# A change to a kernel

A Trainium2 kernel in raw Bass. Each change is traced through the code before it is run; then its result is given, and at the end why.

## The inputs

From the reference program:

~~~python
kernel_name = 'mk_seq_preln_d2_jaxref_r4_36dde3'
~~~

The reference program's inputs, by name, type and shape:

~~~text
L0_attn_x: float32 [4, 1024, 256]
L0_attn_Wq: float32 [256, 1024]
L0_attn_Wk: float32 [256, 1024]
L0_attn_Wv: float32 [256, 1024]
L0_attn_Wbeta: float32 [256, 16]
L0_attn_b_beta: float32 [16]
L0_attn_Wout: float32 [1024, 256]
L0_ffn_Wr: float32 [256, 8]
L0_ffn_W1: float32 [8, 256, 1024]
L0_ffn_W2: float32 [8, 1024, 256]
L1_attn_q_w: float32 [16, 64, 256]
L1_attn_q_b: float32 [16, 1, 64]
L1_attn_k_w: float32 [16, 64, 256]
L1_attn_k_b: float32 [16, 1, 64]
L1_attn_v_w: float32 [16, 64, 256]
L1_attn_v_b: float32 [16, 1, 64]
L1_attn_l_w: float32 [256, 1024]
L1_attn_l_b: float32 [1, 256]
L1_ffn_gate_w: float32 [256, 8]
L1_ffn_gate_b: float32 [8]
L1_ffn_w1: float32 [8, 256, 1024]
L1_ffn_b1: float32 [8, 1024]
L1_ffn_w2: float32 [8, 1024, 256]
L1_ffn_b2: float32 [8, 256]
~~~

## The kernel

This version passes the check below. Parts that the changes do not touch are left out, as marked.

~~~python
import numpy as np
from contextlib import ExitStack
# ... lines 3 to 8 stand in the diff
ALU = mybir.AluOpType
ACT = mybir.ActivationFunctionType
AX = mybir.AxisListType
P = 128
B, S, D = 4, 1024, 256
H, DH = 16, 64
HP = H // 2
KD = D // P
C = 64
NCH = S // C
SUB = 16
LEVELS = 2
LN_EPS = 1e-5
NORM_EPS = 1e-12
SQ_EPS = NORM_EPS * NORM_EPS
C_ID = 0
C_ID2 = C_ID + P
# ... lines 26 to 31 left out
C_TRI = C_SAME + P
C_ONE = C_TRI + P
C_EXP = C_ONE + P
C_RANK = C_EXP + 8
C_ALL = C_RANK + 8
def shape_constants():
    c = np.zeros((P, C_ALL), np.float32)
    row = np.arange(P)[:, None]
    c[:, C_ID:C_ID + P] = row == np.arange(P)[None]
    s, t = row % C, np.arange(C)[None]
    c[:, C_ID2:C_ID2 + C] = s == t
    for l in range(LEVELS):
        size = SUB << l
        same = s // (2 * size) == t // (2 * size)
        c[:, C_LVL + l * C:C_LVL + (l + 1) * C] = same & (t // size % 2 == 1) & (s // size % 2 == 0)
    c[:, C_CAUSAL:C_CAUSAL + C] = -1.0 * (s <= t)
    c[:, C_OWN:C_OWN + C] = -1.0 * ((s // SUB == t // SUB) & (s < t))
    c[:, C_SEL:C_SEL + SUB] = row % SUB == np.arange(SUB)[None]
    c[:, C_BLK:C_BLK + C // SUB] = s // SUB == np.arange(C // SUB)[None]
    c[:, C_SAME:C_SAME + P] = row // SUB == np.arange(P)[None] // SUB
    c[:, C_TRI:C_TRI + P] = row <= np.arange(P)[None]
    c[:, C_ONE:C_ONE + P] = 1.0
    c[:, C_EXP:C_EXP + 8] = np.arange(8)[None]
    c[:, C_RANK:C_RANK + 8] = 8 - np.arange(8)[None]
    return c
# ... lines 57 to 63 stand in the diff
    nc.all_engine_barrier()
class Counts:
    def __init__(self, eng, name, n=3):
        self.eng, self.regs = eng, [eng.alloc_register(f"{name}_count{i}") for i in range(n)]
    def __call__(self, *values):
        for reg, value in zip(self.regs, values):
            self.eng.reg_mov(reg, value)
        return self.regs[:len(values)]
def delta_layer(nc, consts, x, Wq, Wk, Wv, Wbeta, b_beta, Wout, x1):
    held = []
    with ExitStack() as ctx:
        def sb(name, shape, dt=F32):
            return ctx.enter_context(nc.sbuf_tensor("dl_" + name, shape, dt))
        def sem(name):
            held.append(nc.alloc_semaphore(name="dl_" + name))
            return held[-1]
        bank = [ctx.enter_context(nc.psum_tensor(f"dl_bank{i}", [P, 512], F32)) for i in range(8)]
        BG, BP, BSP, BX, BTX, BXT = (0, 1), (2, 3), (4, 5), (0, 1), (2, 3), (4, 5)
        BXN, BBETA, BK, BV, BQ, BKT = 7, 7, (6, 7), (6, 7), (6, 7), (6, 7)
        BR, BU, BO, BN, BY = (6, 7), (6, 7), 6, 7, 6
        cst = sb("cst", [P, C_TRI])
        wq, wk, wv = (sb(n, [P, KD, H * DH]) for n in ("wq", "wk", "wv"))
        wout = sb("wout", [P, HP, D])
        wbeta = sb("wbeta", [P, KD, H])
        bbeta = sb("bbeta", [P, HP])
        x_ln = sb("x_ln", [P, 2, D])
        x_res = sb("x_res", [P, 2, D])
        y = sb("y", [P, 2, D])
        bn = sb("bn", [P, 2, 6])
        mv = sb("mv", [P, 2, 2])
        std = sb("std", [P, 2])
        eps = sb("eps", [P, 1])
        rstd = sb("rstd", [P, 2])
        xn = sb("xn", [P, 2, D])
        xc = sb("xc", [P, 2, KD, P])
        z = sb("z", [P, B, HP])
        ez = sb("ez", [P, B, HP])
        ez1 = sb("ez1", [P, B, HP])
        beta = sb("beta", [P, B, HP])
        sq = sb("sq", [P, 2, HP, DH])
        ss = sb("ss", [P, B, HP])
        ssc = sb("ssc", [P, B, HP])
        kn = sb("kn", [P, B, HP])
        rkn = sb("rkn", [P, B, HP])
        K = sb("K", [P, B, HP, DH])
        V = sb("V", [P, B, HP, DH])
        QT = sb("QT", [P, HP, B, C])
        KT = sb("KT", [P, B, HP, C])
        PT = sb("PT", [P, B, HP, C])
# ... lines 113 to 117 left out
        part = sb("part", [P, SUB, 2 * HP, SUB])
# ... lines 119 to 122 left out
        X = sb("X", [P, 2, HP, C])
        N = sb("N", [P, B, HP, DH])
        R = sb("R", [P, B, HP, DH])
        U = sb("U", [P, B, HP, DH])
        OT = sb("OT", [P, HP, B, C])
        weights, state0 = sem("weights"), sem("state0")
        x_in, r_in, stored = ([sem(f"{n}{u}") for u in range(2)] for n in ("x_in", "r_in", "stored"))
        stats, moments, std_ok, rstd_ok, xn_ok, xt_ps, xc_ok = map(
            sem, ("stats", "moments", "std_ok", "rstd_ok", "xn_ok", "xt_ps", "xc_ok"))
        beta_ps, z_ok, ez_ok, ez1_ok, beta_ok = map(sem, ("beta_ps", "z_ok", "ez_ok", "ez1_ok", "beta_ok"))
        k_ps, sq_ok, ss_ok, ssc_ok, kn_ok, rkn_ok, k_ok = map(
            sem, ("k_ps", "sq_ok", "ss_ok", "ssc_ok", "kn_ok", "rkn_ok", "k_ok"))
        v_ps, v_ok, q_ps, q_ok, kt_ps, kt_ok = map(sem, ("v_ps", "v_ok", "q_ps", "q_ok", "kt_ps", "kt_ok"))
        g_ps, g_ok, p_ps, p_ok, bt_ok = map(sem, ("g_ps", "g_ok", "p_ps", "p_ok", "bt_ok"))
        gm_ok, own_ok, spread_ok, coef_ps, coef_ok, column, ts_ok, tn_ps, tn_ok = map(
            sem, ("gm_ok", "own_ok", "spread_ok", "coef_ps", "coef_ok", "column", "ts_ok", "tn_ps", "tn_ok"))
        x_ps, xx_ok, tx_ps, t_ok, xt2_ps, tt_ok = map(sem, ("x_ps", "xx_ok", "tx_ps", "t_ok", "xt2_ps", "tt_ok"))
        r_ps, r_ok, u_ps, u_ok, o_ps, o_ok, n_ps, n_ok = map(
            sem, ("r_ps", "r_ok", "u_ps", "u_ok", "o_ps", "o_ok", "n_ps", "n_ok"))
        y_ps, y_ok = sem("y_ps"), sem("y_ok")
        start_counts(nc, held)
        ident = cst[:, C_ID:C_ID + P]
# ... lines 145 to 151 left out
        def over_pairs(m):
            return m.unsqueeze(1).broadcast_to([P, HP, C])
# ... lines 154 to 165 left out
        def last(c, u):
# ... lines 167 to 177 left out
        def _(sp):
            def load(dst, c, u, done):
                for h in range(2):
                    sp.dma_start(dst[C * h:C * h + C, u], x[2 * u + h, bass.ts(c, C), :]).then_inc(done[u], 16)
            load(x_ln, 0, 0, x_in)
            load(x_ln, 0, 1, x_in)
            sp.dma_start(cst[:], consts[:, 0:C_TRI]).then_inc(weights, 16)
            sp.dma_start(wk[:], Wk.rearrange("(k p) n -> p k n", p=P)).then_inc(weights, 16)
            sp.dma_start(wbeta[:], Wbeta.rearrange("(k p) n -> p k n", p=P)).then_inc(weights, 16)
            for h in range(2):
                sp.dma_start(bbeta[C * h:C * h + C, :], b_beta.rearrange("(a h) -> h a", h=2)[h:h + 1, :]
                             .broadcast_to([C, HP]), allow_slow_non_contiguous=True).then_inc(weights, 16)
            sp.dma_start(wv[:], Wv.rearrange("(k p) n -> p k n", p=P)).then_inc(weights, 16)
            sp.dma_start(wq[:], Wq.rearrange("(k p) n -> p k n", p=P)).then_inc(weights, 16)
            sp.dma_start(wout[:], Wout.rearrange("(a p) n -> p a n", p=P)).then_inc(weights, 16)
            def store(c, u):
                sp.wait_ge(y_ok, c * 2 + (u + 1 + START))
                for h in range(2):
                    sp.dma_start(x1[2 * u + h, bass.ts(c, C), :], y[C * h:C * h + C, u]).then_inc(stored[u], 16)
            load(x_res, 0, 0, r_in)
            load(x_res, 0, 1, r_in)
            with sp.Fori(0, NCH - 1) as c:
                for u in range(2):
                    sp.wait_ge(xn_ok, c * 2 + (u + 1 + START))
# ... lines 202 to 204 left out
            for u in range(2):
                store(NCH - 1, u)
                sp.wait_ge(stored[u], NCH * 32 + START)
# ... lines 208 to 225 left out
        def _(act):
# ... lines 227 to 258 left out
            def pair_block(c, u, state=True, front=True):
# ... lines 260 to 262 left out
                before, after = ((c - 1, 1), (c, 1)) if u == 0 else ((c, 0), (c + 1, 0))
# ... lines 264 to 316 left out
        def _(dve):
            counts = Counts(dve, "dl")
# ... lines 319 to 470 left out
        def _(pe):
# ... lines 472 to 485 left out
            def turn_x(c, u):
                at = counts(c * 2 + (u + 1 + START), c * 4 + (2 * u - 2 + START))
                pe.wait_ge(weights, ALL_WEIGHTS)
                pe.wait_ge(xn_ok, at[0])
                if not first(c, u):
                    pe.wait_ge(n_ok, at[1])
                for k in range(KD):
                    last = pe.transpose(bank[BXN][:, k * P:(k + 1) * P], xn[:, u, k * P:(k + 1) * P], ident)
                last.then_inc(xt_ps, 1)
# ... lines 495 to 623 left out
            def project(c, u):
                pe.wait_ge(o_ok, c * 4 + (2 * u + 2 + START))
                for a in range(HP):
                    last = pe.matmul(bank[BY][:, 0:D], OT[:, a, 2 * u:2 * u + 2].rearrange("p b t -> p (b t)"),
                                     wout[:, a], start=(a == 0), stop=(a == HP - 1))
                last.then_inc(y_ps, 1)
# ... lines 630 to 658 left out
            def pair_block(c, u, state=True, front=True):
                before, after = ((c - 1, 1), (c, 1)) if u == 0 else ((c, 0), (c + 1, 0))
# ... lines 661 to 670 left out
E_N = 8
F = 1024
NT = B * S // P
GT = 4
def expert_layer(nc, name, consts, x, Wr, br, W1, b1, W2, b2, cap, keeps_dropped, out, slots, answers):
# ... lines 676 to 682 left out
    held = []
    with ExitStack() as ctx:
        def sb(n, shape, dt=F32):
            return ctx.enter_context(nc.sbuf_tensor(f"{name}_{n}", shape, dt))
        def sem(n):
            held.append(nc.alloc_semaphore(name=f"{name}_{n}"))
            return held[-1]
        bank = [ctx.enter_context(nc.psum_tensor(f"{name}_bank{i}", [P, 512], F32)) for i in range(8)]
        cst = sb("cst", [P, C_ALL])
        wr = sb("wr", [P, KD, E_N])
        bias_r = sb("bias_r", [P, E_N])
        x_all = sb("x_all", [P, NT, D])
        xn_all = sb("xn_all", [P, NT, D])
        xn = sb("xn", [P, GT, D])
        bn = sb("bn", [P, GT, 6])
        mv = sb("mv", [P, GT, 2])
        eps = sb("eps", [P, 1])
        std = sb("std", [P, GT])
        rstd = sb("rstd", [P, GT])
        xT = sb("xT", [P, GT, KD, P])
# ... lines 703 to 721 left out
        const_in, x_in, zeroed, zero_ok, eps_ok = map(sem, ("const_in", "x_in", "zeroed", "zero_ok", "eps_ok"))
        w_in = [sem("w_in0"), sem("w_in1")]
        stats, moments, std_ok, rstd_ok, xn_ok, xn_kept, xT_ps, xT_ok, lg_ps, lg_ok = map(
            sem, ("stats", "moments", "std_ok", "rstd_ok", "xn_ok", "xn_kept", "xT_ps", "xT_ok", "lg_ps", "lg_ok"))
# ... lines 726 to 729 left out
        mixed, out_ok, stored = map(sem, ("mixed", "out_ok", "stored"))
        fetched = [sem(f"fetched{g}") for g in range(NT // GT)]
        ident = cst[:, C_ID:C_ID + P]
        N_CONST = 2 + (3 if biased else 0)
        x_t = x.rearrange("b s d -> (b s) d").rearrange("(n p) d -> p n d", p=P)
        out_t = out.rearrange("b s d -> (b s) d").rearrange("(n p) d -> p n d", p=P)
# ... lines 736 to 790 left out
        def _(act):
            counts = Counts(act, name)
# ... lines 793 to 806 left out
            with act.Fori(0, E_N // 2) as i:
# ... lines 808 to 812 left out
                for u in range(2):
                    e = i * 2 + u
                    for n, (f, q) in enumerate(blocks):
# ... lines 816 to 819 left out
                        if biased:
                            act.activation(dst, bank[2 + n % 4][:, 0:half], ACT.Gelu_apprx_tanh,
                                           bias=b1_sb[:, e, f:f + 1]).then_inc(h_act, 1)
# ... lines 823 to 825 left out
        def _(dve):
            counts = Counts(dve, name)
# ... lines 828 to 832 left out
            with dve.Fori(0, NT // GT) as g:
# ... lines 834 to 846 left out
                for j in range(GT):
                    dve.tensor_scalar(xn[:, j], x_all[:, g * GT + j], mv[:, j, 0:1], rstd[:, j:j + 1],
                                      ALU.subtract, ALU.mult).then_inc(xn_ok, 1)
                dve.wait_ge(lg_ps, g + 1)
                if biased:
                    dve.tensor_tensor(logit[:, bass.ts(g, GT)],
                                      bank[6][:, 0:GT * E_N].rearrange("p (j e) -> p j e", j=GT),
                                      bias_r[:].unsqueeze(1).broadcast_to([P, GT, E_N]), ALU.add).then_inc(lg_ok, 1)
# ... lines 855 to 862 left out
            top, esum, prob, rank, pos, kept, factor, dropped, slot, sin, sout, _ = (v[:] for v in per_token)
# ... lines 864 to 894 left out
            with dve.Fori(0, E_N // 2) as i:
                for u in range(2):
                    e = i * 2 + u
                    for j in range(nrow):
                        dve.wait_ge(rT_ps, e * nrow + j + 1)
                        dve.tensor_copy(rowsT[:, :, j * rp:(j + 1) * rp],
                                        bank[j % 2][:, 0:KD * rp].rearrange("p (k t) -> p k t", k=KD)).then_inc(rT_ok, 1)
# ... lines 902 to 909 left out
                    for j in range(nrow):
                        dve.wait_ge(a_ps, e * nrow + j + 1)
                        dve.tensor_copy(ans[:, j], bank[6 + j % 2][0:rp, 0:D]).then_inc(a_ok, 1)
            for t in range(NT):
                if t % GT == 0:
                    dve.wait_ge(fetched[t // GT], 16 * GT)
                if keeps_dropped:
                    dve.scalar_tensor_tensor(got[:, t], got[:, t], factor[:, t:t + 1], x_all[:, t],
                                             ALU.mult, ALU.add).then_inc(mixed, 1)
                    dve.wait_ge(mixed, t + 1)
                    dve.scalar_tensor_tensor(got[:, t], xn_all[:, t], dropped[:, t:t + 1], got[:, t],
                                             ALU.mult, ALU.add).then_inc(out_ok, 1)
                else:
                    dve.scalar_tensor_tensor(got[:, t], got[:, t], factor[:, t:t + 1], x_all[:, t],
                                             ALU.mult, ALU.add).then_inc(out_ok, 1)
        @block.tensor
        def _(pe):
            counts = Counts(pe, name)
            pe.wait_ge(const_in, 16 * N_CONST)
            with pe.Fori(0, NT // GT) as g:
                for u in range(2):
                    pe.wait_ge(xn_ok, g * GT + 2 * u + 2)
                    pe.wait_ge(xT_ok, g * 2)
                    for j in range(2):
                        for k in range(KD):
                            last = pe.transpose(bank[u][:, (j * KD + k) * P:(j * KD + k + 1) * P],
                                                xn[:, 2 * u + j, k * P:(k + 1) * P], ident)
                    last.then_inc(xT_ps, 1)
                pe.wait_ge(xT_ok, g * 2 + 2)
                pe.wait_ge(lg_ok, g)
                for j in range(GT):
                    for k in range(KD):
                        last = pe.matmul(bank[6][:, j * E_N:(j + 1) * E_N], xT[:, j, k], wr[:, k],
                                         start=(k == 0), stop=(k == KD - 1))
                last.then_inc(lg_ps, 1)
            pe.wait_ge(chain, 8)
            oh = route[2][:].rearrange("p t e -> p (t e)")
            pe.matmul(bank[0][:, 0:NT * E_N], cst[:, C_TRI:C_TRI + P], oh, start=True, stop=True).then_inc(count_ps, 1)
            pe.matmul(bank[1][:, 0:NT * E_N], cst[:, C_ONE:C_ONE + P], oh, start=True, stop=True).then_inc(count_ps, 1)
            pe.wait_ge(slot_ok, 2)
            with pe.Fori(0, E_N // 2) as i:
                for u in range(2):
                    e = i * 2 + u
                    pe.wait_ge(rows_in, e * 16 + 16)
                    for j in range(nrow):
                        pe.wait_ge(rT_ok, e * nrow + j - 1 if j >= 2 else e * nrow)
                        for k in range(KD):
                            last = pe.transpose(bank[j % 2][:, k * rp:(k + 1) * rp],
                                                rows[:, u, j, k * P:(k + 1) * P], ident[0:rp, 0:rp])
                        last.then_inc(rT_ps, 1)
                    pe.wait_ge(rT_ok, (e + 1) * nrow)
                    pe.wait_ge(w_in[u], i * 32 + 32)
                    for n, (f, q) in enumerate(blocks):
# ... lines 963 to 968 left out
                        for k in range(KD):
                            last = pe.matmul(bank[2 + n % 4][:, 0:half], w1[:, u, k, f * P:(f + 1) * P],
                                             rowsT[:, k, q * half:(q + 1) * half],
                                             start=(k == 0), stop=(k == KD - 1))
                        last.then_inc(h_ps, 1)
                    for j in range(nrow):
                        at = counts(e * nrow + max(j - 1, 0), (e + 1) * on_act, (e + 1) * (NB - on_act))
                        pe.wait_ge(const_in, 16 * N_CONST)
# ... lines 977 to 980 left out
                        if biased:
                            pe.matmul(bank[6 + j % 2][0:rp, 0:D], cst[0:1, C_ONE:C_ONE + rp], b2_sb[:, e],
                                      start=True, stop=False)
                        for f in range(FT):
                            last = pe.matmul(bank[6 + j % 2][0:rp, 0:D], hid[:, f, j * rp:(j + 1) * rp],
                                             w2[:, u, f], start=(f == 0 and not biased), stop=(f == FT - 1))
                        last.then_inc(a_ps, 1)
    clear(nc, held)
TB = S // P
def attention_layer(nc, consts, x, WqT, WkT, WvT, bq, bk, bv, WoT, bo, out):
    QH = S // 512
    UNITS = 2 * TB
    held = []
    with ExitStack() as ctx:
        def sb(n, shape, dt=F32):
            return ctx.enter_context(nc.sbuf_tensor(f"at_{n}", shape, dt))
        def sem(n):
            held.append(nc.alloc_semaphore(name=f"at_{n}"))
            return held[-1]
# ... lines 1000 to 1012 stand in the diff
        eps = sb("eps", [P, 1])
# ... lines 1014 to 1235 stand in the diff
    def scratch(name, shape):
        return nc.dram_tensor(name, shape, F32, kind="Internal").ap()
    x1, x2, x3 = (scratch(n, [B, S, D]) for n in ("x1", "x2", "x3"))
    cap0, cap1 = int(1.25 * B * S / E_N), 160
    slots0, answers0 = scratch("slots0", [E_N * cap0, D]), scratch("answers0", [E_N * cap0, D])
    slots1, answers1 = scratch("slots1", [E_N * cap1, D]), scratch("answers1", [E_N * cap1, D])
    delta_layer(nc, consts, x, Wq, Wk, Wv, Wbeta, b_beta, Wout, x1)
    expert_layer(nc, "m0", consts, x1, Wr, None, W1, None, W2, None, cap0, True, x2, slots0, answers0)
    attention_layer(nc, consts, x2, WqT, WkT, WvT, bq, bk, bv, WoT, bo, x3)
    expert_layer(nc, "m1", consts, x3, gate_w, gate_b, w1, b1, w2, b2, cap1, False, out, slots1, answers1)
def kernel(**inputs):
    import concourse.bacc as bacc
    from concourse.bass_utils import run_bass_kernel_spmd
    def rows(name):
        a = np.asarray(inputs[name])
        return np.ascontiguousarray(a.reshape(-1, a.shape[-1]).T)
    flat = lambda name: np.ascontiguousarray(np.asarray(inputs[name]).reshape(-1))
    plain = lambda name: np.ascontiguousarray(inputs[name])
    arrays = {"consts": shape_constants()}
# ... lines 1255 to 1264 left out
    args = [nc.dram_tensor(n, a.shape, mybir.dt.from_np(a.dtype), kind="ExternalInput").ap() for n, a in arrays.items()]
    out = nc.dram_tensor("out", (B, S, D), F32, kind="ExternalOutput").ap()
# ... lines 1267 to 1269 left out
~~~

## The check

Each version is built for the chip and then run in the instruction-level simulator with its race detector on. The run must end, and the outputs must be finite and agree with the reference within bounds. A version can fail by a data race, a semaphore race, a deadlock, NaN or inf, wrong values, a read of memory that it has not written, or a refusal by the build. The simulator fills memory that was never written with NaN and refuses most reads of bytes that still belong to an earlier tile.

## Change 1, to the kernel above

~~~diff
--- before.py
+++ after.py
@@ -3,6 +3,7 @@
 import concourse.bass as bass
 from concourse import mybir
 F32 = mybir.dt.float32
+F32R = mybir.dt.float32r
 BF16 = mybir.dt.bfloat16
 I32 = mybir.dt.int32
 U32 = mybir.dt.uint32
@@ -57,7 +58,7 @@
 def clear(nc, held):
     nc.clear_and_free_semaphores(held)
     nc.all_engine_barrier()
-START = 1
+START = 2
 def start_counts(nc, held):
     for s in held:
         nc.sync.sem_inc(s, START)
@@ -1000,13 +1001,15 @@
         score = [ctx.enter_context(nc.psum_tensor(f"at_score{i}", [P, S], F32)) for i in range(2)]
         mix = ctx.enter_context(nc.psum_tensor("at_mix", [P, S], F32))
         bank = [ctx.enter_context(nc.psum_tensor(f"at_bank{i}", [P, 512], F32)) for i in range(2)]
-        cst = sb("cst", [P, C_ONE + P])
-        w = sb("w", [P, 2, 3, KD, P])
+        ident = sb("ident", [P, P])
+        wqk = sb("wqk", [P, 2, 2, KD, P])
+        wv = sb("wv", [P, KD, H * DH])
         wo = sb("wo", [P, HP, D])
         b_q, b_k = sb("b_q", [P, HP]), sb("b_k", [P, HP])
         b_v = sb("b_v", [P, H * DH])
-        b_o = sb("b_o", [1, D])
-        x_all = sb("x_all", [P, TB, D])
+        b_o = sb("b_o", [P, D])
+        x_ln = sb("x_ln", [P, TB, D])
+        x_res = sb("x_res", [P, TB, D])
         xn = sb("xn", [P, TB, D])
         bn = sb("bn", [P, TB, 6])
         mv = sb("mv", [P, TB, 2])
@@ -1014,222 +1017,354 @@
         std = sb("std", [P, TB])
         rstd = sb("rstd", [P, TB])
         xT = sb("xT", [P, KD, S])
-        Q = sb("Q", [P, 2, S])
-        K = sb("K", [P, S])
-        V = sb("V", [P, TB, P])
+        Q = sb("Q", [P, 2, 2, S], F32R)
+        KH = sb("KH", [P, 2, 2, S], F32R)
+        KL = sb("KL", [P, 2, 2, S], F32R)
+        V = sb("V", [P, 2, TB, P])
         E = sb("E", [P, 4, S])
         top, ntop, esum, rsum = (sb(n, [P, 4]) for n in ("top", "ntop", "esum", "rsum"))
         Vs = sb("Vs", [P, 4, DH])
         CT = sb("CT", [P, HP, S])
-        y = sb("y", [P, TB, D])
-        const_in, zero_ok, x_in = map(sem, ("const_in", "zero_ok", "x_in"))
-        y_out = sem("y_out")
-        w_in = [sem("w_in0"), sem("w_in1")]
+        const_in, eps_ok, x_in, r_in, res_ok, stored = map(sem, ("const_in", "eps_ok", "x_in", "r_in", "res_ok", "stored"))
         stats, moments, std_ok, rstd_ok, xn_ok, xT_ps, xT_ok = map(
             sem, ("stats", "moments", "std_ok", "rstd_ok", "xn_ok", "xT_ps", "xT_ok"))
-        q_ps, q_ok, k_ps, k_ok, v_ps, v_ok = map(sem, ("q_ps", "q_ok", "k_ps", "k_ok", "v_ps", "v_ok"))
+        q_ps, qh_ok, ql_ok, k_ps, kh_ok, kl_ok, v_ps, v_ok = map(
+            sem, ("q_ps", "qh_ok", "ql_ok", "k_ps", "kh_ok", "kl_ok", "v_ps", "v_ok"))
         s_ps, top_ok, ntop_ok, e_ok, rsum_ok, vs_ok, c_ps, ct_ok = map(
             sem, ("s_ps", "top_ok", "ntop_ok", "e_ok", "rsum_ok", "vs_ok", "c_ps", "ct_ok"))
         o_ps, y_ok = sem("o_ps"), sem("y_ok")
-        ident = cst[:, C_ID:C_ID + P]
-        N_CONST = 6
+        late_in = sem("late_in")
+        w_in = [sem(f"w_in{u}") for u in range(2)]
+        start_counts(nc, held)
+        ALL_CONST = 16 * 3 + START
+        ALL_LATE = 16 * 4 + START
         x_t = x.rearrange("b (n p) d -> b p n d", p=P)
         out_t = out.rearrange("b (n p) d -> b p n d", p=P)
+        HEAD = [slice(0, DH), slice(DH, P)]
+        def over_pairs(eng, body):
+            def batch(b, last):
+                with eng.Fori(0, HP // 2 - 1) as a2:
+                    for u in range(2):
+                        body(b, a2 * 2 + u, u, b * (HP // 2) + a2, False, False)
+                body(b, HP - 2, 0, b * (HP // 2) + HP // 2 - 1, False, False)
+                body(b, HP - 1, 1, b * (HP // 2) + HP // 2 - 1, not last, last)
+            with eng.Fori(0, B - 1) as b:
+                batch(b, False)
+            batch(B - 1, True)
+        def piece_of(t, turn, end):
+            if end:
+                return []
+            if turn:
+                return {3: [("q", 0), ("q", 1)], 4: [("k", 0)], 5: [("k", 1)], 6: [("v", 0)], 7: [("v", 1)]}.get(t, [])
+            return {1: [("q", 0)], 2: [("q", 1)], 3: [("k", 0)], 4: [("k", 1)], 5: [("v", 0)], 6: [("v", 1)]}.get(t, [])
         block = ctx.enter_context(nc.Block())
         @block.sync
         def _(sp):
-            sp.dma_start(cst[:], consts[:, 0:C_ONE + P]).then_inc(const_in, 16)
+            def weights_of(a, parity):
+                for i, wt in enumerate((WqT, WkT)):
+                    sp.dma_start(wqk[:, parity, i], wt.rearrange("(k p) n -> p k n", p=P)[:, :, bass.ts(a, P)]
+                                 ).then_inc(w_in[parity], 16)
+            sp.dma_start(x_ln[:], x_t[0]).then_inc(x_in, 16)
+            sp.dma_start(ident[:], consts[:, C_ID:C_ID + P]).then_inc(const_in, 16)
+            weights_of(0, 0)
             sp.dma_start(b_q[:], bq.rearrange("(a p) -> p a", p=P), allow_slow_non_contiguous=True).then_inc(const_in, 16)
             sp.dma_start(b_k[:], bk.rearrange("(a p) -> p a", p=P), allow_slow_non_contiguous=True).then_inc(const_in, 16)
-            sp.dma_start(b_v[:], bv.unsqueeze(0).broadcast_to([P, H * DH])).then_inc(const_in, 16)
-            sp.dma_start(b_o[:], bo.unsqueeze(0)).then_inc(const_in, 16)
-            sp.dma_start(wo[:], WoT.rearrange("(a p) d -> p a d", p=P)).then_inc(const_in, 16)
-            with sp.Fori(0, B) as b:
-                sp.wait_ge(y_ok, b * TB)
-                sp.dma_start(x_all[:], x_t[b]).then_inc(x_in, 16)
-                with sp.Fori(0, HP // 2) as a2:
+            sp.dma_start(wv[:], WvT.rearrange("(k p) n -> p k n", p=P)).then_inc(late_in, 16)
+            sp.dma_start(b_v[:], bv.unsqueeze(0).broadcast_to([P, H * DH])).then_inc(late_in, 16)
+            weights_of(1, 1)
+            sp.dma_start(x_res[:], x_t[0]).then_inc(r_in, 16)
+            sp.dma_start(b_o[:], bo.unsqueeze(0).broadcast_to([P, D])).then_inc(late_in, 16)
+            sp.dma_start(wo[:], WoT.rearrange("(a p) d -> p a d", p=P)).then_inc(late_in, 16)
+            def next_weights(n, a, parity):
+                sp.wait_ge(k_ps, n * 2 + 2 + START)
+                weights_of(a, parity)
+            def batch(b, last):
+                with sp.Fori(0, HP // 2 - 1) as a2:
                     for u in range(2):
-                        a = a2 * 2 + u
-                        sp.wait_ge(v_ps, (b * HP + a2 * 2) * 2)
-                        for i, wt in enumerate((WqT, WkT, WvT)):
-                            sp.dma_start(w[:, u, i], wt.rearrange("(k p) n -> p k n", p=P)[:, :, bass.ts(a, P)]
-                                         ).then_inc(w_in[u], 16)
+                        next_weights(b * HP + a2 * 2 + u, a2 * 2 + u + 2, u)
+                if not last:
+                    for u in range(2):
+                        next_weights(b * HP + HP - 2 + u, u, u)
+                    sp.wait_ge(xn_ok, b * TB + TB + START)
+                    sp.dma_start(x_ln[:], x_t[b + 1]).then_inc(x_in, 16)
+                sp.wait_ge(y_ok, b * TB + TB + START)
+                sp.dma_start(out_t[b], x_res[:]).then_inc(stored, 16)
+                sp.wait_ge(stored, b * 16 + 16 + START)
+                if not last:
+                    sp.dma_start(x_res[:], x_t[b + 1]).then_inc(r_in, 16)
+            with sp.Fori(0, B - 1) as b:
+                batch(b, False)
+            batch(B - 1, True)
         @block.gpsimd
         def _(pool):
-            pool.memset(Q[:], 0.0).then_inc(zero_ok, 1)
+            pool.wait_ge(late_in, ALL_LATE)
             with pool.Fori(0, B) as b:
-                pool.wait_ge(y_ok, b * TB + TB)
-                pool.dma_start(out_t[b], y[:]).then_inc(y_out, 16)
-            pool.wait_ge(y_out, 16 * B)
+                pool.wait_ge(r_in, b * 16 + 16 + START)
+                pool.tensor_tensor(x_res[:], x_res[:], b_o[:].unsqueeze(1).broadcast_to([P, TB, D]),
+                                   ALU.add).then_inc(res_ok, 1)
         @block.scalar
         def _(act):
             counts = Counts(act, "at")
-            act.wait_ge(const_in, 16 * N_CONST)
-            act.wait_ge(zero_ok, 2)
-            with act.Fori(0, B) as b:
-                act.wait_ge(moments, b * TB + TB)
+            def root(b):
+                act.wait_ge(moments, b * TB + TB + START)
                 act.activation(std[:], mv[:, :, 1], ACT.Sqrt, bias=eps[:, 0:1]).then_inc(std_ok, 1)
-                for u in range(TB // 2):
-                    act.wait_ge(xT_ps, b * 4 + u + 1)
-                    act.activation(xT[:, :, 2 * u * P:(2 * u + 2) * P].rearrange("p k (j t) -> p k j t", j=2),
-                                   bank[u % 2][:].rearrange("p (k j t) -> p k j t", k=KD, j=2),
-                                   ACT.Copy).then_inc(xT_ok, 1)
-                with act.Fori(0, HP) as a:
-                    n = b * HP + a
-                    for q in range(QH):
-                        at = counts(n * 2 + q + 1)
-                        act.wait_ge(zero_ok, 2)
-                        act.wait_ge(q_ps, at[0])
-                        for h in range(2):
-                            r = slice(DH * h, DH * h + DH)
-                            act.activation(Q[r, h, q * 512:(q + 1) * 512], bank[q][r], ACT.Identity,
-                                           bias=b_q[r, bass.ds(a, 1)]).then_inc(q_ok, 1)
-                    for i in range(UNITS):
-                        act.wait_ge(ntop_ok, n * UNITS + i + 1)
-                        if i >= 4:
-                            act.wait_ge(c_ps, n * TB + i // 2 - 1)
-                        act.activation(E[:, i % 4], score[i % 2][:], ACT.Exp, scale=1.0 / 8.0,
-                                       bias=ntop[:, i % 4:i % 4 + 1], accum_out=esum[:, i % 4:i % 4 + 1]
-                                       ).then_inc(e_ok, 1)
-                    at = counts(n * TB + TB)
-                    act.wait_ge(zero_ok, 2)
-                    act.wait_ge(c_ps, at[0])
-                    act.activation(CT[:, bass.ds(a, 1)].rearrange("p o s -> p (o s)"), mix[:], ACT.Copy).then_inc(ct_ok, 1)
+            def transposed(b, u):
+                act.wait_ge(xT_ps, b * 4 + u + 1 + START)
+                act.activation(xT[:, :, 2 * u * P:(2 * u + 2) * P].rearrange("p k (j t) -> p k j t", j=2),
+                               bank[u % 2][:].rearrange("p (k j t) -> p k j t", k=KD, j=2),
+                               ACT.Copy).then_inc(xT_ok, 1)
+            def high(kind, n, a, parity, q):
+                cols = slice(q * 512, (q + 1) * 512)
+                at = counts(n * 2 + q + 1 + START)
+                act.wait_ge(const_in, ALL_CONST)
+                if kind == "q":
+                    act.wait_ge(q_ps, at[0])
+                    for h in range(2):
+                        act.activation(Q[HEAD[h], parity, h, cols], bank[q][HEAD[h]], ACT.Identity,
+                                       bias=b_q[HEAD[h], bass.ds(a, 1)]).then_inc(qh_ok, 1)
+                if kind == "k":
+                    act.wait_ge(k_ps, at[0])
+                    for h in range(2):
+                        for to in range(2):
+                            act.activation(KH[HEAD[to], parity, h, cols], bank[q][HEAD[h]], ACT.Identity,
+                                           bias=b_k[HEAD[h], bass.ds(a, 1)]).then_inc(kh_ok, 1)
+            def exponentials(n, t, h):
+                i = 2 * t + h
+                act.wait_ge(ntop_ok, n * UNITS + i + 1 + START)
+                act.wait_ge(c_ps, n * TB + t - 1 + START)
+                act.activation(E[:, i % 4], score[h][:], ACT.Exp, scale=1.0 / 8.0,
+                               bias=ntop[:, i % 4:i % 4 + 1], accum_out=esum[:, i % 4:i % 4 + 1]).then_inc(e_ok, 1)
+            def body(b, a, parity, twos, turn, end):
+                n = b * HP + a
+                for t in range(TB):
+                    after = (n, t + 1) if t + 1 < TB else (n + 1, 0)
+                    last = end and t == TB - 1
+                    if not last:
+                        exponentials(*after, 0)
+                    if turn and t == 0:
+                        root(b + 1)
+                    for kind, q in piece_of(t, turn, end):
+                        high(kind, n + 1, 0 if turn else a + 1, 1 - parity, q)
+                    if not last:
+                        exponentials(*after, 1)
+                    if turn and t in (1, 2):
+                        transposed(b + 1, 2 * t - 2)
+                        transposed(b + 1, 2 * t - 1)
+                at = counts(n * TB + TB + START)
+                act.wait_ge(const_in, ALL_CONST)
+                act.wait_ge(c_ps, at[0])
+                act.activation(CT[:, bass.ds(a, 1)].rearrange("p o s -> p (o s)"), mix[:], ACT.Copy).then_inc(ct_ok, 1)
+            act.wait_ge(eps_ok, 1 + START)
+            root(0)
+            for u in range(TB // 2):
+                transposed(0, u)
+            for q in range(QH):
+                high("q", 0, 0, 0, q)
+            for q in range(QH):
+                high("k", 0, 0, 0, q)
+            exponentials(0, 0, 0)
+            exponentials(0, 0, 1)
+            over_pairs(act, body)
         @block.vector
         def _(dve):
             counts = Counts(dve, "at")
-            dve.memset(eps[:], LN_EPS).then_inc(zero_ok, 1)
-            dve.wait_ge(const_in, 16 * N_CONST)
-            with dve.Fori(0, B) as b:
-                dve.wait_ge(x_in, b * 16 + 16)
+            def statistics(b):
+                dve.wait_ge(x_in, b * 16 + 16 + START)
                 for j in range(TB):
-                    dve.bn_stats(bn[:, j], x_all[:, j]).then_inc(stats, 1)
+                    dve.bn_stats(bn[:, j], x_ln[:, j]).then_inc(stats, 1)
                 for j in range(TB):
-                    at = counts(b * TB + j + 1)
-                    dve.wait_ge(const_in, 16 * N_CONST)
+                    at = counts(b * TB + j + 1 + START)
+                    dve.wait_ge(const_in, ALL_CONST)
                     dve.wait_ge(stats, at[0])
                     dve.bn_aggr(mv[:, j], bn[:, j]).then_inc(moments, 1)
-                dve.wait_ge(std_ok, b + 1)
+            def normalise(b):
+                dve.wait_ge(std_ok, b + 1 + START)
                 dve.reciprocal(rstd[:], std[:]).then_inc(rstd_ok, 1)
-                dve.wait_ge(rstd_ok, b + 1)
+                dve.wait_ge(rstd_ok, b + 1 + START)
                 for j in range(TB):
-                    dve.tensor_scalar(xn[:, j], x_all[:, j], mv[:, j, 0:1], rstd[:, j:j + 1],
+                    dve.tensor_scalar(xn[:, j], x_ln[:, j], mv[:, j, 0:1], rstd[:, j:j + 1],
                                       ALU.subtract, ALU.mult).then_inc(xn_ok, 1)
-                with dve.Fori(0, HP) as a:
-                    n = b * HP + a
-                    for q in range(QH):
-                        dve.wait_ge(k_ps, n * 2 + q + 1)
-                        dve.tensor_scalar(K[:, q * 512:(q + 1) * 512], bank[q][:], b_k[:, bass.ds(a, 1)], None,
-                                          ALU.add).then_inc(k_ok, 1)
-                    for q in range(2):
-                        dve.wait_ge(v_ps, n * 2 + q + 1)
-                        dve.tensor_tensor(V[:, 4 * q:4 * q + 4], bank[q][:].rearrange("p (j d) -> p j d", j=4),
-                                          b_v[:, bass.ts(a, P)].unsqueeze(1).broadcast_to([P, 4, P]),
-                                          ALU.add).then_inc(v_ok, 1)
-                    def scale_value(i):
-                        dve.wait_ge(e_ok, n * UNITS + i + 1)
-                        dve.reciprocal(rsum[:, i % 4:i % 4 + 1], esum[:, i % 4:i % 4 + 1]).then_inc(rsum_ok, 1)
-                        dve.wait_ge(rsum_ok, n * UNITS + i + 1)
-                        if i >= 4:
-                            dve.wait_ge(c_ps, n * TB + i // 2 - 1)
-                        if i == 0:
-                            dve.wait_ge(v_ok, n * 2 + 2)
-                        h = i % 2
-                        dve.tensor_scalar(Vs[:, i % 4], V[:, i // 2, DH * h:DH * h + DH], rsum[:, i % 4:i % 4 + 1],
-                                          None, ALU.mult).then_inc(vs_ok, 1)
-                    for i in range(UNITS):
-                        dve.wait_ge(s_ps, n * UNITS + i + 1)
-                        if i == 0:
-                            dve.wait_ge(e_ok, n * UNITS)
-                        dve.tensor_reduce(top[:, i % 4:i % 4 + 1], score[i % 2][:], AX.X, ALU.max).then_inc(top_ok, 1)
-                        dve.wait_ge(top_ok, n * UNITS + i + 1)
-                        dve.tensor_scalar(ntop[:, i % 4:i % 4 + 1], top[:, i % 4:i % 4 + 1], -1.0 / 8.0, None,
-                                          ALU.mult).then_inc(ntop_ok, 1)
-                        if i >= 1:
-                            scale_value(i - 1)
-                    scale_value(UNITS - 1)
-                dve.wait_ge(y_out, b * 16)
+            def low(kind, n, a, parity, q):
+                cols = slice(q * 512, (q + 1) * 512)
+                if kind == "q":
+                    at = counts(n * 4 + 2 * q + 2 + START)
+                    dve.wait_ge(const_in, ALL_CONST)
+                    dve.wait_ge(qh_ok, at[0])
+                    for h in range(2):
+                        dve.scalar_tensor_tensor(Q[HEAD[1 - h], parity, h, cols], bank[q][HEAD[h]],
+                                                 b_q[HEAD[h], bass.ds(a, 1)], Q[HEAD[h], parity, h, cols].bitcast(F32),
+                                                 ALU.add, ALU.subtract).then_inc(ql_ok, 1)
+                if kind == "k":
+                    at = counts(n * 8 + 4 * q + 4 + START)
+                    dve.wait_ge(const_in, ALL_CONST)
+                    dve.wait_ge(kh_ok, at[0])
+                    for h in range(2):
+                        dve.scalar_tensor_tensor(KL[HEAD[h], parity, h, cols], bank[q][HEAD[h]],
+                                                 b_k[HEAD[h], bass.ds(a, 1)], KH[HEAD[h], parity, h, cols].bitcast(F32),
+                                                 ALU.add, ALU.subtract).then_inc(kl_ok, 1)
+                    for h in range(2):
+                        dve.wait_ge(kl_ok, n * 8 + 4 * q + h + 1 + START)
+                        dve.tensor_copy(KL[HEAD[1 - h], parity, h, cols],
+                                        KL[HEAD[h], parity, h, cols].bitcast(F32)).then_inc(kl_ok, 1)
+                if kind == "v":
+                    dve.wait_ge(v_ps, n * 2 + q + 1 + START)
+                    dve.tensor_tensor(V[:, parity, 4 * q:4 * q + 4], bank[q][:].rearrange("p (j d) -> p j d", j=4),
+                                      b_v[:, bass.ts(a, P)].unsqueeze(1).broadcast_to([P, 4, P]),
+                                      ALU.add).then_inc(v_ok, 1)
+            def maximum(n, t, h):
+                i = 2 * t + h
+                dve.wait_ge(s_ps, n * UNITS + i + 1 + START)
+                dve.tensor_reduce(top[:, i % 4:i % 4 + 1], score[h][:], AX.X, ALU.max).then_inc(top_ok, 1)
+                dve.wait_ge(top_ok, n * UNITS + i + 1 + START)
+                dve.tensor_scalar(ntop[:, i % 4:i % 4 + 1], top[:, i % 4:i % 4 + 1], -1.0 / 8.0, None,
+                                  ALU.mult).then_inc(ntop_ok, 1)
+            def scale_values(n, t, parity):
+                i = 2 * t % 4
+                dve.wait_ge(e_ok, n * UNITS + 2 * t + 2 + START)
+                dve.reciprocal(rsum[:, i:i + 2], esum[:, i:i + 2]).then_inc(rsum_ok, 1)
+                dve.wait_ge(rsum_ok, n * TB + t + 1 + START)
+                dve.wait_ge(v_ok, n * 2 + t // 4 + 1 + START)
+                dve.wait_ge(c_ps, n * TB + t - 1 + START)
+                for h in range(2):
+                    dve.tensor_scalar(Vs[:, i + h], V[:, parity, t, HEAD[h]], rsum[:, i + h:i + h + 1],
+                                      None, ALU.mult).then_inc(vs_ok, 1)
+            def add_residual(b):
+                dve.wait_ge(res_ok, b + 1 + START)
                 for j in range(TB):
-                    dve.wait_ge(o_ps, b * TB + j + 1)
-                    dve.tensor_tensor(y[:, j], bank[j % 2][:, 0:D], x_all[:, j], ALU.add).then_inc(y_ok, 1)
+                    dve.wait_ge(o_ps, b * TB + j + 1 + START)
+                    dve.tensor_tensor(x_res[:, j], bank[j % 2][:, 0:D], x_res[:, j], ALU.add).then_inc(y_ok, 1)
+            def body(b, a, parity, twos, turn, end):
+                n = b * HP + a
+                for t in range(TB):
+                    after = (n, t + 1) if t + 1 < TB else (n + 1, 0)
+                    scale_values(n, t, parity)
+                    if not (end and t == TB - 1):
+                        maximum(*after, 0)
+                        maximum(*after, 1)
+                    if turn and t == 0:
+                        statistics(b + 1)
+                    if turn and t == 1:
+                        normalise(b + 1)
+                    for kind, q in piece_of(t, turn, end):
+                        low(kind, n + 1, 0 if turn else a + 1, 1 - parity, q)
+                if turn or end:
+                    add_residual(b)
+            dve.memset(eps[:], LN_EPS).then_inc(eps_ok, 1)
+            dve.wait_ge(const_in, ALL_CONST)
+            statistics(0)
+            normalise(0)
+            for q in range(QH):
+                low("q", 0, 0, 0, q)
+            for q in range(QH):
+                low("k", 0, 0, 0, q)
+            maximum(0, 0, 0)
+            maximum(0, 0, 1)
+            dve.wait_ge(late_in, ALL_LATE)
+            for q in range(QH):
+                low("v", 0, 0, 0, q)
+            over_pairs(dve, body)
         @block.tensor
         def _(pe):
             counts = Counts(pe, "at")
-            pe.wait_ge(const_in, 16 * N_CONST)
-            pe.wait_ge(zero_ok, 2)
-            with pe.Fori(0, B) as b:
-                for u in range(TB // 2):
-                    pe.wait_ge(xn_ok, b * TB + 2 * u + 2)
-                    if u >= 2:
-                        pe.wait_ge(xT_ok, b * 4 + u - 1)
-                    else:
-                        pe.wait_ge(y_ok, b * TB)
+            def turn_x(b, u):
+                if u < 2:
+                    pe.wait_ge(v_ok, b * HP * 2 + u - 1 + START)
+                else:
+                    pe.wait_ge(xT_ok, b * 4 + u - 1 + START)
+                pe.wait_ge(xn_ok, b * TB + 2 * u + 2 + START)
+                for k in range(KD):
+                    for j in range(2):
+                        last = pe.transpose(bank[u % 2][:, (k * 2 + j) * P:(k * 2 + j + 1) * P],
+                                            xn[:, 2 * u + j, k * P:(k + 1) * P], ident[:])
+                last.then_inc(xT_ps, 1)
+            def project(kind, b, outputs, n, a, parity, twos, q):
+                if kind == "q":
+                    at = counts(n * 2 + q - 1 + START, b * 4 + 4 + START, outputs * TB + START)
+                    pe.wait_ge(const_in, ALL_CONST)
+                    pe.wait_ge(w_in[parity], twos * 32 + 32 + START)
+                    pe.wait_ge(v_ok, at[0])
+                    pe.wait_ge(xT_ok, at[1])
+                    pe.wait_ge(y_ok, at[2])
+                if kind == "k":
+                    at = counts(n * 4 + 2 * q + 2 + START)
+                    pe.wait_ge(const_in, ALL_CONST)
+                    pe.wait_ge(ql_ok, at[0])
+                if kind == "v":
+                    at = counts(n * 8 + 4 * q + 2 + START)
+                    pe.wait_ge(const_in, ALL_CONST)
+                    pe.wait_ge(kl_ok, at[0])
+                    for j in range(4):
+                        for k in range(KD):
+                            last = pe.matmul(bank[q][:, j * P:(j + 1) * P], xT[:, k, (4 * q + j) * P:(4 * q + j + 1) * P],
+                                             wv[:, k, bass.ts(a, P)], start=(k == 0), stop=(k == KD - 1))
+                    last.then_inc(v_ps, 1)
+                else:
                     for k in range(KD):
-                        for j in range(2):
-                            last = pe.transpose(bank[u % 2][:, (k * 2 + j) * P:(k * 2 + j + 1) * P],
-                                                xn[:, 2 * u + j, k * P:(k + 1) * P], ident)
-                    last.then_inc(xT_ps, 1)
-                at = counts(b * 4 + 4)
-                pe.wait_ge(const_in, 16 * N_CONST)
-                pe.wait_ge(xT_ok, at[0])
-                with pe.Fori(0, HP // 2) as a2:
-                    for u in range(2):
-                        n = b * HP + a2 * 2 + u
-                        pe.wait_ge(w_in[u], (b * 4 + a2) * 48 + 48)
-                        for q in range(QH):
-                            for k in range(KD):
-                                last = pe.matmul(bank[q][:], w[:, u, 0, k], xT[:, k, q * 512:(q + 1) * 512],
-                                                 start=(k == 0), stop=(k == KD - 1))
-                            last.then_inc(q_ps, 1)
-                        for q in range(QH):
-                            pe.wait_ge(q_ok, n * 4 + 2 * q + 2)
-                            for k in range(KD):
-                                last = pe.matmul(bank[q][:], w[:, u, 1, k], xT[:, k, q * 512:(q + 1) * 512],
-                                                 start=(k == 0), stop=(k == KD - 1))
-                            last.then_inc(k_ps, 1)
-                        for q in range(2):
-                            pe.wait_ge(k_ok, n * 2 + q + 1)
-                            for j in range(4):
-                                for k in range(KD):
-                                    last = pe.matmul(bank[q][:, j * P:(j + 1) * P],
-                                                     xT[:, k, (4 * q + j) * P:(4 * q + j + 1) * P], w[:, u, 2, k],
-                                                     start=(k == 0), stop=(k == KD - 1))
-                            last.then_inc(v_ps, 1)
-                        pe.wait_ge(v_ok, n * 2 + 2)
-                        def scores(i):
-                            if i >= 2:
-                                pe.wait_ge(e_ok, n * UNITS + i - 1)
-                            for q in range(QH):
-                                last = pe.matmul(score[i % 2][:, q * 512:(q + 1) * 512],
-                                                 K[:, (i // 2) * P:(i // 2 + 1) * P],
-                                                 Q[:, i % 2, q * 512:(q + 1) * 512], start=True, stop=True)
-                            last.then_inc(s_ps, 1)
-                        def context(t):
-                            pe.wait_ge(vs_ok, n * UNITS + 2 * t + 2)
-                            if t == 0:
-                                pe.wait_ge(ct_ok, n)
-                            for q in range(QH):
-                                for h in range(2):
-                                    i = (2 * t + h) % 4
-                                    last = pe.matmul(mix[DH * h:DH * h + DH, q * 512:(q + 1) * 512], Vs[:, i],
-                                                     E[:, i, q * 512:(q + 1) * 512],
-                                                     start=(t == 0), stop=(t == TB - 1))
-                            last.then_inc(c_ps, 1)
-                        for t in range(TB):
-                            scores(2 * t)
-                            scores(2 * t + 1)
-                            if t:
-                                context(t - 1)
-                        context(TB - 1)
-                pe.wait_ge(ct_ok, b * HP + HP)
+                        last = pe.matmul(bank[q][:], wqk[:, parity, 0 if kind == "q" else 1, k],
+                                         xT[:, k, q * 512:(q + 1) * 512], start=(k == 0), stop=(k == KD - 1))
+                    last.then_inc(q_ps if kind == "q" else k_ps, 1)
+            def scores(n, t, h, parity):
+                i = 2 * t + h
+                pe.wait_ge(e_ok, n * UNITS + i - 1 + START)
+                if i == 0:
+                    pe.wait_ge(ql_ok, n * 4 + 4 + START)
+                    pe.wait_ge(kl_ok, n * 8 + 8 + START)
+                for part in (KH, KL):
+                    for q in range(QH):
+                        last = pe.matmul(score[h][:, q * 512:(q + 1) * 512], part[:, parity, h, t * P:(t + 1) * P],
+                                         Q[:, parity, h, q * 512:(q + 1) * 512], start=part is KH, stop=part is KL)
+                last.then_inc(s_ps, 1)
+            def context(n, t):
+                pe.wait_ge(vs_ok, n * UNITS + 2 * t + 2 + START)
+                if t == 0:
+                    pe.wait_ge(ct_ok, n + START)
+                for q in range(QH):
+                    for h in range(2):
+                        i = (2 * t + h) % 4
+                        last = pe.matmul(mix[HEAD[h], q * 512:(q + 1) * 512], Vs[:, i],
+                                         E[:, i, q * 512:(q + 1) * 512], start=(t == 0), stop=(t == TB - 1))
+                last.then_inc(c_ps, 1)
+            def output(b, end):
+                pe.wait_ge(ct_ok, b * HP + HP + START)
                 for j in range(TB):
+                    if j == 0:
+                        pe.wait_ge(v_ok, 2 * B * HP + START if end else (b + 1) * HP * 2 + 2 + START)
                     if j >= 2:
-                        pe.wait_ge(y_ok, b * TB + j - 1)
-                    pe.matmul(bank[j % 2][:, 0:D], cst[0:1, C_ONE:C_ONE + P], b_o[:], start=True, stop=False)
+                        pe.wait_ge(y_ok, b * TB + j - 1 + START)
                     for a in range(HP):
                         last = pe.matmul(bank[j % 2][:, 0:D], CT[:, a, j * P:(j + 1) * P], wo[:, a],
-                                         start=False, stop=(a == HP - 1))
+                                         start=(a == 0), stop=(a == HP - 1))
                     last.then_inc(o_ps, 1)
+            def body(b, a, parity, twos, turn, end):
+                n = b * HP + a
+                for t in range(TB):
+                    after = (n, t + 1) if t + 1 < TB else (n + 1, 0)
+                    its = parity if t + 1 < TB else 1 - parity
+                    last = end and t == TB - 1
+                    if not last:
+                        scores(*after, 0, its)
+                    for kind, q in piece_of(t, turn, end):
+                        project(kind, b + 1 if turn else b, b, n + 1, 0 if turn else a + 1, 1 - parity, twos + parity, q)
+                    if not last:
+                        scores(*after, 1, its)
+                    context(n, t)
+                    if turn and t in (1, 2):
+                        turn_x(b + 1, 2 * t - 2)
+                        turn_x(b + 1, 2 * t - 1)
+                if turn or end:
+                    output(b, end)
+            pe.wait_ge(const_in, ALL_CONST)
+            for u in range(TB // 2):
+                turn_x(0, u)
+            for kind in ("q", "k"):
+                for q in range(QH):
+                    project(kind, 0, 0, 0, 0, 0, 0, q)
+            scores(0, 0, 0, 0)
+            scores(0, 0, 1, 0)
+            pe.wait_ge(late_in, ALL_LATE)
+            for q in range(QH):
+                project("v", 0, 0, 0, 0, 0, 0, q)
+            over_pairs(pe, body)
     clear(nc, held)
 def seq_kernel(nc, consts, x, Wq, Wk, Wv, Wbeta, b_beta, Wout, Wr, W1, W2,
                WqT, bq, WkT, bk, WvT, bv, WoT, bo, gate_w, gate_b, w1, b1, w2, b2, out):
~~~

### Trace

1. Diff inventory.
- `F32R` alias added.
- `START` goes 1 to 2, which moves every offset in `delta_layer` too.
- Attention buffers: `cst` becomes `ident`; `w` splits into double-buffered `wqk` and whole `wv`; `x_all` becomes `x_ln`/`x_res`; `y` goes; `Q`, `KH`, `KL` are F32R with two parities; `V` gains a parity; `b_o` spans 128 partitions.
- Semaphores: low/high ones, `late_in`, `res_ok`, `stored`, with `start_counts`.
- All five engine programs are rewritten: pair n+1 is projected during pair n, and the next batch's layer norm runs in the last pair.

2. START. `start_counts` adds `START` to each held semaphore. Printed delta waits carry the symbol: `c * 2 + (u + 1 + START)`, `NCH * 32 + START`. `first(c, u)` still guards the n_ok wait. The other delta waits are left out. In attention the smallest target is `n * TB + t - 1 + START` = 1 at n=t=0, met at once. The constant follows a register term, so an intermediate may be -1; the sum is still 1. How the builder lowers that is not shown.

3. Space. SBUF per partition: ident 512, wqk 4096, wv 8192, wo 8192, b_v 4096, b_o 1024, x_ln/x_res/xn 24576, xT 8192, Q/KH/KL 49152, V 8192, E 16384, Vs 1024, CT 32768, small ones under 1 KiB: about 163 KiB, below the 208 KiB the Trainium skill's SBUF page calls usable. PSUM: 4+2+2 = 8 banks.

4. Are the split scores right? `Q[HEAD[h], parity, h]` holds the high part of Q, `Q[HEAD[1 - h], parity, h]` the low. `KH` goes to both halves through `for to in range(2)`, `KL` through the STT plus `tensor_copy`. Contracting 128 rows gives KH·QH + KH·QL, then KL·QH + KL·QL: the full product. All rows are written, so removing the Q memset leaves nothing unwritten. The matmul operands are both F32R and written as F32R; DVE reads use `.bitcast(F32)`. The STT has one PSUM tensor, and its SBUF inputs share a start partition. `start=part is KH` opens each of two banks once.

5. Do bank[0] and bank[1] hand over in order? For pair n, q=0: PE q waits `v_ok` n*2-1 (v0 of pair n-1). Act adds 2 to `qh_ok`; DVE waits n*4+2, so the two reads of the bank do not overlap. PE k waits `ql_ok` n*4+2. Act adds 4 to `kh_ok`; DVE waits n*8+4. PE v waits `kl_ok` n*8+2, both STTs; the later copies touch SBUF only. q=1 gives n*2, +4, +8, +6. `scores` at i=0 waits for all 8. Closed.

6. Turn of batch, n=7. `turn_x(1, 0)` waits `v_ok` 15: v0 of pair 7, the last user of bank[0]. `turn_x(1, 2)` waits `xT_ok` 5. The q projections at t=3 wait `xT_ok` 8 and `y_ok` 0. `output(0)` waits `v_ok` 18, both V pieces of pair 8. Pair 9's q waits `y_ok` 8, the whole residual. At the end it is 2*4*8 = 64 = 32 pairs*2. xT is overwritten only after `xT_ps`, behind pair 7's projections, and matmuls complete in program order per the Trainium skill's TensorE page.

7. Weights. Load m of a parity leaves 32(m+1). Pair 1: `twos + parity` = 0, target 32. Pair 2: parity 1, 0+1, target 64. Pair 8: body(7) has twos 3, 3+1 = 4, fifth even load, target 160. A refill waits `k_ps` n*2+2, after q and k of that slot. The earlier load was fully awaited by PE, so two loads cannot mix counts. `const_in` has 3 DMAs and `late_in` 4 (wv, b_v, b_o, wo), each awaited in full.

8. Slots of four. `exponentials` for t+1 waits `c_ps` n*8+t, so context t-1, the reader of the same E slots, is done; that context waited for Vs, hence for the esum read. Vs at t waits contexts through t-2. `ntop` is rewritten after DVE waited `e_ok` for both heads of t, past the t-1 reader. `score[h]` is reused after `e_ok` n*16+i-1, i.e. exp i-2, itself after the maximum. `mix` restarts after `ct_ok` n. The CT copy of pair 8 waits context 7 of pair 8, which PE issues after `output(0)`.

9. Can the new orders deadlock? Body n, t=0 of a turn: act does exp(t+1, 0), then `root`, which needs `moments`. DVE runs `statistics` after maximum(.,1), which needs scores(.,1); PE needs only exp(n,0,1), already issued. No cycle. At t=3, act's high q needs PE's projections, which need `xT_ok` from act t=2. At t=4, k0 needs DVE's low q0 of t=3, needing act's high of t=3. v1 at t=7 needs k1 low of t=5. `add_residual` needs `o_ps`; PE's j=0 needs v1 low, which DVE issues first. SP issues x_ln of b+1 after `k_ps` of pair 7, finished in body 6. Closed.

10. Residual. x_res: DMA, `r_in`, Pool adds b_o, `res_ok`, DVE adds PSUM, `y_ok`, store, `stored`, reload. Pool touches only SBUF. x_ln reload waits `xn_ok` b*8+8. mv of batch b+1 is written after DVE waited `std_ok` of b. RAW pairs on DVE (stats, rstd, top, rsum, kl) have their own waits, as the Trainium skill's VectorE page demands.

11. Tail. The last store is awaited before `clear`; every load was awaited by its consumer. Semaphores total 34, few against the 256 on the core, of which some are reserved.

12. No fault follows from the printed lines. Riskiest is PE refilling `bank[q]` for the next pair while act and DVE both read it; the `ql_ok`/`kl_ok`/`v_ok` waits close it. The remaining doubts are how the builder treats the offsets and F32R outputs, and delta lines left out. The forecast is that it passes.

Verdict before the run: it passes the check (chance of passing: 80 in 100).

### Result

The version passed the check.

## Why change 1 passed

A near version deadlocked:

~~~text
DeadlockException: Deadlock detected!
simulate(): machine quiescent with 18 timeline(s) still parked — deadlock:
  Core 0: PE waits for DVE, DVE waits for PE.
  The program has branches, so an instruction said to be still to come may never run.
  Core 0: PE is stuck at I-10006 (Matmult, kernel.py:1303): at_y_ok (Sem130) is 2 and must be >= 10. DVE I-8155 (TensorTensor, kernel.py:1235) would add 1, but comes 73 instructions after I-8006, where DVE is stuck; 15 more instructions would add to it.
  Core 0: DVE is stuck at I-8006 (TensorReduce, kernel.py:1217): at_s_ps (Sem121) is 123 and must be >= 124. PE I-9100 (Matmult, kernel.py:1314) adds 1 on e
~~~

From that version to this one:

~~~diff
--- before.py
+++ after.py
@@ -1278,7 +1278,7 @@
                                             xn[:, 2 * u + j, k * P:(k + 1) * P], ident[:])
                 last.then_inc(xT_ps, 1)
-            def project(kind, b, n, a, parity, twos, q):
+            def project(kind, b, outputs, n, a, parity, twos, q):
                 if kind == "q":
-                    at = counts(n * 2 + q - 1 + START, b * 4 + 4 + START, b * TB + START)
+                    at = counts(n * 2 + q - 1 + START, b * 4 + 4 + START, outputs * TB + START)
                     pe.wait_ge(const_in, ALL_CONST)
                     pe.wait_ge(w_in[parity], twos * 32 + 32 + START)
@@ -1345,5 +1345,5 @@
                         scores(*after, 0, its)
                     for kind, q in piece_of(t, turn, end):
-                        project(kind, b + 1 if turn else b, n + 1, 0 if turn else a + 1, 1 - parity, twos + parity, q)
+                        project(kind, b + 1 if turn else b, b, n + 1, 0 if turn else a + 1, 1 - parity, twos + parity, q)
                     if not last:
                         scores(*after, 1, its)
@@ -1359,10 +1359,10 @@
             for kind in ("q", "k"):
                 for q in range(QH):
-                    project(kind, 0, 0, 0, 0, 0, q)
+                    project(kind, 0, 0, 0, 0, 0, 0, q)
             scores(0, 0, 0, 0)
             scores(0, 0, 1, 0)
             pe.wait_ge(late_in, ALL_LATE)
             for q in range(QH):
-                project("v", 0, 0, 0, 0, 0, q)
+                project("v", 0, 0, 0, 0, 0, 0, q)
             over_pairs(pe, body)
     clear(nc, held)
~~~

The risky place is the q projection of the next batch's first pair, which PE issues inside the last pair of batch b, before `output(b, end)`. `output` supplies `o_ps`, without which `add_residual(b)` cannot raise `y_ok`. So that projection may only wait for residuals of earlier batches.

The line is `outputs * TB + START`, called with `outputs` = b. At the first turn the target is 0*8+2 = 2, already met.

The near version used `b * TB + START` with b+1: 8+2 = 10. Its message shows PE stuck with `y_ok` at 2, needing 10. DVE needs `s_ps` 124 = 7*16+9+1+2, that is pair 7, t=4, h=1. PE issues the q pieces at t=3 between `scores(*after, 0, its)` and `scores(*after, 1, its)`, so `s_ps` stays at 123. DVE's residual adds lie after that maximum: a cycle.

The lower target exposes no bank. Pair 8 waits `v_ok` and `xT_ok` 8 for `bank[q]`; `output(0, ...)` waits `v_ok` 18, after pair 8's V reads; pair 9's q waits `y_ok` 8 past START.

The rule comes from the code, confirmed by the message: a target may not count increments, here DVE's on `y_ok`, that depend on work the waiting engine issues only after the wait. The pass itself is a simulator result; chip behaviour is not run.

The trace in hindsight. The forecast was right. Step 6 decided it, with "`y_ok` 0" for the turn's q projection, `v_ok` 18 for the output and `y_ok` 8 for pair 9; all three recount correctly. Step 9, the deadlock step, follows `xT_ok`, the low parts, `o_ps` and `k_ps` but never joins the `y_ok` target to the later `output(b, end)`, and step 12 names bank refill as the riskiest place, so the real risk was computed but not argued.

Step 2 on delta waits and step 12 rested partly on left-out lines. The result settles, for the build and simulator, the doubts about negative intermediate offsets, F32R outputs and START of 2 in the unseen delta waits.

To carry over. When a projection for the next batch is moved ahead of the current batch's output on the same engine, work out its wait target at the turn with real numbers and check that every increment it counts can happen before that point; then check that the lower target still covers the shared bank.
